# Re-staggering the attention pipeline so that the Q/K projection runs one step ahead of the other stages on the tensor, vector and scalar engines

A Trainium2 kernel in raw Bass, reviewed for correctness before it was run.

## The reference

~~~python
import numpy as np
import jax
import jax.numpy as jnp
def _softmax(x, axis=-1):
    return jax.nn.softmax(x, axis=axis)
def _gelu(x):
    return jax.nn.gelu(x, approximate=True)
def _silu(x):
    return jax.nn.silu(x)
def _sigmoid(x):
    return jax.nn.sigmoid(x)
def _layernorm(x, axis=-1, eps=1e-05):
    m = jnp.mean(x, axis=axis, keepdims=True)
    v = jnp.var(x, axis=axis, keepdims=True)
    return (x - m) / jnp.sqrt(v + eps)
def _scatter_add(tgt, idx, src, axis=0):
    return tgt.at[idx].add(src)
def _segment_sum(src, seg, n):
    return jax.ops.segment_sum(src, seg, n)
kernel_name = 'mk_decoder_postln_d1_seqx_r8_d3d1ed'
def setup_inputs(seed: int=0):
    np.random.seed(seed)
    _w = jnp.asarray
    def _rec_inputs():
        import jax
        import jax.numpy as jnp
        _rk = jax.random.key(seed)
        x = 7.22e-05 + 1 * jax.random.normal(jax.random.fold_in(_rk, 1), (64, 64, 256), jnp.float32)
        _lenS = 64 - jax.random.randint(jax.random.fold_in(_rk, 7), (64,), 0, max(1, 64 // 4) + 1, jnp.int32)
        _lenS2 = 64 - jax.random.randint(jax.random.fold_in(_rk, 8), (64,), 0, max(1, 64 // 4) + 1, jnp.int32)
        _ctx_2048P = jax.random.normal(jax.random.fold_in(_rk, 11), (64, 16, 256), jnp.float32)
        _ctx_2048c = jax.random.dirichlet(jax.random.fold_in(_rk, 511), 0.3 * jnp.ones((16,), jnp.float32), (64, 64))
        _ctx_2048t = jnp.einsum('bsk,bkd->bsd', _ctx_2048c, _ctx_2048P)
        _ctx_2048t = _ctx_2048t * jax.lax.rsqrt(jnp.mean(jnp.square(_ctx_2048t)) + 1e-12) * 0.953939
        ctx_2048 = 4.13588e-05 + 0.999923 * (_ctx_2048t + 0.3 * jax.random.normal(jax.random.fold_in(_rk, 611), (64, 64, 256), jnp.float32))
        return (x, ctx_2048)
    x, ctx_2048 = _rec_inputs()
    def _L0_attn_setup():
        import jax, jax.numpy as jnp
        import numpy as np
        B, S, D, H = (2, 256, 256, 16)
        HD = D // H
        NEG = jnp.float32(-1000000000.0)
        key = jax.random.key(seed)
        ks = jax.random.split(key, 6)
        slopes = np.array([2 ** (-8.0 * (i + 1) / H) for i in range(H)], dtype=np.float32)
        return {'hidden_states': jax.random.normal(ks[0], (B, S, D), jnp.float32), 'qkv_w': jax.random.normal(ks[1], (3 * D, D), jnp.float32) * (1.0 / np.sqrt(D)), 'qkv_b': jax.random.normal(ks[2], (3 * D,), jnp.float32) * 0.01, 'out_w': jax.random.normal(ks[3], (D, D), jnp.float32) * (1.0 / np.sqrt(D)), 'out_b': jax.random.normal(ks[4], (D,), jnp.float32) * 0.01, 'alibi_slopes': jnp.asarray(slopes)}
    _L0_attn_all = _L0_attn_setup()
    _L0_attn_in = {k: v for k, v in _L0_attn_all.items() if k in ('qkv_w', 'qkv_b', 'out_w', 'out_b', 'alibi_slopes')}
    del _L0_attn_all
    def _L0_xattn_setup():
        import jax, jax.numpy as jnp
        import numpy as np
        B, S, DIM, HD = (4, 128, 256, 128)
        H = DIM // HD
        GN_EPS = 0.001
        def _decay_masks(n_heads, seq_len):
            gam = 1.0 - 2.0 ** (-5.0 - jnp.arange(n_heads, dtype=jnp.float32))
            idx = jnp.arange(seq_len, dtype=jnp.float32)
            expo = idx[None, :] - idx[:, None]
            D = jnp.where(expo[None, :, :] <= 0, gam[:, None, None] ** expo[None, :, :], 0.0)
            return D / jnp.sqrt(D.sum(axis=-1))[:, None, :]
        key = jax.random.key(seed)
        ks = jax.random.split(key, 8)
        x = jax.random.normal(ks[0], (B, S, DIM), dtype=jnp.float32)
        k = jax.random.normal(ks[1], (B, S, DIM), dtype=jnp.float32)
        v = jax.random.normal(ks[2], (B, S, DIM), dtype=jnp.float32)
        Wh = jax.random.normal(ks[3], (H, HD, HD), dtype=jnp.float32) / np.sqrt(HD)
        wg_w = jax.random.normal(ks[4], (DIM, DIM), dtype=jnp.float32) / np.sqrt(DIM)
        wo_w = jax.random.normal(ks[5], (DIM, DIM), dtype=jnp.float32) / np.sqrt(DIM)
        gn_gamma = jnp.ones((DIM,), dtype=jnp.float32)
        gn_beta = jnp.zeros((DIM,), dtype=jnp.float32)
        return {'x': x, 'k': k, 'v': v, 'Wh': Wh, 'wg_w': wg_w, 'wo_w': wo_w, 'gn_gamma': gn_gamma, 'gn_beta': gn_beta}
    _L0_xattn_all = _L0_xattn_setup()
    _L0_xattn_in = {k: v for k, v in _L0_xattn_all.items() if k in ('Wh', 'wg_w', 'wo_w', 'gn_gamma', 'gn_beta')}
    del _L0_xattn_all
    def _L0_ffn_setup():
        import jax, jax.numpy as jnp
        import numpy as np
        B, S, H = (2, 64, 256)
        E, I, K = (64, 176, 6)
        NS = 2
        SH_I = I * NS
        key = jax.random.key(seed)
        ks = jax.random.split(key, 6)
        s = 0.02
        return {'hidden_states': jax.random.normal(ks[0], (B, S, H), jnp.float32), 'gate_w': jax.random.normal(ks[1], (E, H), jnp.float32) * s, 'experts_w1': jax.random.normal(ks[2], (E, I, H), jnp.float32) * s, 'experts_w2': jax.random.normal(ks[3], (E, H, I), jnp.float32) * s, 'shared_gate_up': jax.random.normal(ks[4], (2 * SH_I, H), jnp.float32) * s, 'shared_down': jax.random.normal(ks[5], (H, SH_I), jnp.float32) * s}
    _L0_ffn_all = _L0_ffn_setup()
    _L0_ffn_in = {k: v for k, v in _L0_ffn_all.items() if k in ('gate_w', 'experts_w1', 'experts_w2', 'shared_gate_up', 'shared_down')}
    del _L0_ffn_all
    return {'x': x, 'ctx_2048': ctx_2048, 'L0_attn_qkv_w': _L0_attn_in['qkv_w'], 'L0_attn_qkv_b': _L0_attn_in['qkv_b'], 'L0_attn_out_w': _L0_attn_in['out_w'], 'L0_attn_out_b': _L0_attn_in['out_b'], 'L0_attn_alibi_slopes': _L0_attn_in['alibi_slopes'], 'L0_xattn_Wh': _L0_xattn_in['Wh'], 'L0_xattn_wg_w': _L0_xattn_in['wg_w'], 'L0_xattn_wo_w': _L0_xattn_in['wo_w'], 'L0_xattn_gn_gamma': _L0_xattn_in['gn_gamma'], 'L0_xattn_gn_beta': _L0_xattn_in['gn_beta'], 'L0_ffn_gate_w': _L0_ffn_in['gate_w'], 'L0_ffn_experts_w1': _L0_ffn_in['experts_w1'], 'L0_ffn_experts_w2': _L0_ffn_in['experts_w2'], 'L0_ffn_shared_gate_up': _L0_ffn_in['shared_gate_up'], 'L0_ffn_shared_down': _L0_ffn_in['shared_down']}
def reference(x, ctx_2048, L0_attn_qkv_w, L0_attn_qkv_b, L0_attn_out_w, L0_attn_out_b, L0_attn_alibi_slopes, L0_xattn_Wh, L0_xattn_wg_w, L0_xattn_wo_w, L0_xattn_gn_gamma, L0_xattn_gn_beta, L0_ffn_gate_w, L0_ffn_experts_w1, L0_ffn_experts_w2, L0_ffn_shared_gate_up, L0_ffn_shared_down):
    import jax
    import jax.numpy as jnp
    def _L0_attn_ref(hidden_states, qkv_w, qkv_b, out_w, out_b, alibi_slopes):
        import jax, jax.numpy as jnp
        import numpy as np
        B, S, D, H = (2, 256, 256, 16)
        HD = D // H
        NEG = jnp.float32(-1000000000.0)
        b, s, d = hidden_states.shape
        qkv = hidden_states @ qkv_w.T + qkv_b
        q, k, v = jnp.split(qkv, 3, axis=-1)
        q = q.reshape(b, s, H, HD)
        k = k.reshape(b, s, H, HD)
        v = v.reshape(b, s, H, HD)
        scale = 1.0 / np.sqrt(HD)
        scores = jnp.einsum('bqhd,bkhd->bhqk', q, k) * scale
        pos = jnp.arange(s)
        rel = (pos[None, :] - pos[:, None]).astype(jnp.float32)
        bias = alibi_slopes[:, None, None] * rel
        causal = pos[None, :] <= pos[:, None]
        scores = jnp.where(causal[None, None], scores + bias[None], NEG)
        attn = jax.nn.softmax(scores, axis=-1)
        out = jnp.einsum('bhqk,bkhd->bqhd', attn, v).reshape(b, s, d)
        out = out @ out_w.T + out_b
        return out
    def _L0_xattn_ref(x, k, v, Wh, wg_w, wo_w, gn_gamma, gn_beta):
        import jax, jax.numpy as jnp
        import numpy as np
        B, S, DIM, HD = (4, 128, 256, 128)
        H = DIM // HD
        GN_EPS = 0.001
        def _decay_masks(n_heads, seq_len):
            gam = 1.0 - 2.0 ** (-5.0 - jnp.arange(n_heads, dtype=jnp.float32))
            idx = jnp.arange(seq_len, dtype=jnp.float32)
            expo = idx[None, :] - idx[:, None]
            D = jnp.where(expo[None, :, :] <= 0, gam[:, None, None] ** expo[None, :, :], 0.0)
            return D / jnp.sqrt(D.sum(axis=-1))[:, None, :]
        b, s, dim = x.shape
        h, hd, _ = Wh.shape
        xh = x.reshape(b, s, h, hd)
        kh = k.reshape(b, s, h, hd)
        vh = v.reshape(b, s, h, hd)
        Q = jnp.einsum('bshd,hde->bshe', xh, Wh)
        K = jnp.einsum('bshd,hde->bshe', kh, Wh)
        V = jnp.einsum('bshd,hde->bshe', vh, Wh)
        scores = jnp.einsum('bshe,bthe->bhst', Q, K) / jnp.sqrt(jnp.float32(hd))
        Dn = _decay_masks(h, s)
        masked = scores * Dn[None, :, :, :]
        A = jnp.maximum(jnp.abs(masked.sum(axis=0)), 1.0)
        O = jnp.einsum('hst,bthe->bshe', A, V).reshape(b, s, dim)
        mu = O.mean(axis=-1, keepdims=True)
        var = O.var(axis=-1, keepdims=True)
        Y = (O - mu) / jnp.sqrt(var + GN_EPS) * gn_gamma + gn_beta
        W = jax.nn.relu(x @ wg_w)
        return W * Y @ wo_w
    def _L0_ffn_ref(hidden_states, gate_w, experts_w1, experts_w2, shared_gate_up, shared_down):
        import jax, jax.numpy as jnp
        import numpy as np
        B, S, H = (2, 64, 256)
        E, I, K = (64, 176, 6)
        NS = 2
        SH_I = I * NS
        orig_shape = hidden_states.shape
        x = hidden_states.reshape(-1, orig_shape[-1])
        router_logits = x @ gate_w.T
        probs = jax.nn.softmax(router_logits, axis=-1)
        topk_w, topk_idx = jax.lax.top_k(probs, K)
        topk_w = topk_w / jnp.sum(topk_w, axis=-1, keepdims=True)
        combine = jnp.sum(jax.nn.one_hot(topk_idx, E, dtype=x.dtype) * topk_w[..., None], axis=1)
        h = jax.nn.silu(jnp.einsum('th,eih->tei', x, experts_w1))
        y = jnp.einsum('tei,ehi->teh', h, experts_w2)
        routed_out = jnp.einsum('teh,te->th', y, combine)
        gu = x @ shared_gate_up.T
        g, u = jnp.split(gu, 2, axis=-1)
        shared_out = jax.nn.silu(g) * u @ shared_down.T
        return (routed_out + shared_out).reshape(orig_shape)
    x = _layernorm(x + _L0_attn_ref(x, L0_attn_qkv_w, L0_attn_qkv_b, L0_attn_out_w, L0_attn_out_b, L0_attn_alibi_slopes), axis=-1)
    x = _layernorm(x + _L0_xattn_ref(x, ctx_2048, ctx_2048, L0_xattn_Wh, L0_xattn_wg_w, L0_xattn_wo_w, L0_xattn_gn_gamma, L0_xattn_gn_beta), axis=-1)
    x = _layernorm(x + _L0_ffn_ref(x, L0_ffn_gate_w, L0_ffn_experts_w1, L0_ffn_experts_w2, L0_ffn_shared_gate_up, L0_ffn_shared_down), axis=-1)
    return x
_drawn_inputs = setup_inputs
def setup_inputs(seed=0):
    import zlib
    import numpy as np
    out = dict(_drawn_inputs(seed))
    spreads = {'L0_xattn_gn_gamma': (1.0, 0.2), 'L0_xattn_gn_beta': (0.0, 0.1)}
    factors = {'L0_attn_qkv_b': 4.73,
     'L0_attn_out_b': 6.032,
     'L0_ffn_gate_w': 3.251,
     'L0_ffn_experts_w1': 3.101,
     'L0_ffn_experts_w2': 3.077,
     'L0_ffn_shared_gate_up': 2.843,
     'L0_ffn_shared_down': 2.843}
    for name, (base, spread) in spreads.items():
        noise = np.random.default_rng([zlib.crc32(name.encode()), seed]).standard_normal(out[name].shape)
        drawn = base * np.exp(spread * noise) if base else spread * noise
        out[name] = jnp.asarray(drawn.astype(out[name].dtype))
    for name, factor in factors.items():
        out[name] = (out[name] * factor).astype(out[name].dtype)
    return out
~~~

## The kernel before

This version passed the check below.

Parts that the change does not touch are left out, as marked.

~~~python
from contextlib import ExitStack
import math
import numpy as np
import concourse.bass as bass
from concourse import mybir
F32 = mybir.dt.float32
BF16 = mybir.dt.bfloat16
I32 = mybir.dt.int32
U32 = mybir.dt.uint32
ACT = mybir.ActivationFunctionType
ALU = mybir.AluOpType
AX = mybir.AxisListType.X
P = 128
B, S, D = 64, 64, 256
T = B * S
NT = T // P
H, HD = 16, 16
VD = HD + 1
RH = 2
E, I, K = 64, 176, 6
IC = I // 2
SH = 2 * I
SC = 3
SE = (0, P, SH - P)
BLOCKS = T * K // P + E
FILL = 4
BW = BLOCKS + 8
WS1, WS2 = 4, 8
ROW = D + 2 * K
NOWHERE = 1 << 20
SPARE = BLOCKS - 1
HUGE = 3e38
CHOSEN = 1 << 16
ORD = NT + 1
ORDER = [8 * m + 2 * g + par for g in range(4) for m in range(2) for par in range(2)]
LN_EPS, GN_EPS = 1e-5, 1e-3
PAGE = ("need", "start", "filled", "beyond", "taken", "base", "place", "moved", "kept", "top")
PER_TILE = {"pt_ready": 2, "pt_evac": 2, "w1_copied": 4, "w2_copied": 4, "h_ready": 2, "gu_ready": 2, "uplace_done": 2, "page_steps": len(PAGE)}
IM = 128
IR = I - IM
IQ = 64
W1 = 2 * (IM + IQ)
UW = W1 + 2 * D
QUAD_CREDIT = {"ux_evac": 4, "silu_done": 5, "y_evac": 6}
CREDIT = 6
def decoder_layer(nc, a, out):
    listd = nc.dram_tensor("expert_rows", ((BLOCKS + 1) * P, ROW), F32, kind="Internal").ap()
    yd = nc.dram_tensor("expert_results", (T * K, D), F32, kind="Internal").ap()
    with ExitStack() as ctx:
        def sb(name, shape, dt=F32):
            return ctx.enter_context(nc.sbuf_tensor(name, shape, dt))
        sems = {}
        def sem(name):
            if name not in sems:
                sems[name] = ctx.enter_context(nc.semaphore(name))
# ... lines 56 to 68 left out
        def drain(lags, ways, since, until=None):
            deep = -(-max(l for l, _ in lags) // ways) * ways
            for s in range(NT + since, NT + (deep if until is None else until)):
                for l, f in lags:
                    if 0 <= s - l < NT:
                        f((s - l) // ways, (s - l) % ways)
        def tiles(eng, lags, ways=2, until=None):
            deep = -(-max(l for l, _ in lags) // ways) * ways
            for s in range(deep):
# ... lines 78 to 284 left out
        psum = ctx.enter_context(nc.psum_tensor("psum", [P, 8, 512], F32))
# ... lines 286 to 338 left out
        def _(sp):
# ... lines 340 to 355 left out
            def load_b(k, u):
                t = 2 * k + u
                sp.wait_ge(*ev("a_added", t - 2))
                load(sp, cbt[u][:], a["ctx_t"][:, bass.ds(t * P, P)].rearrange("(c p) n -> p c n", p=P), f"cbt_ld{u}")
            tiles(sp, [(0, load_a), (0, fill), (6, load_b)])
            def load_c(k, u):
                t = 4 * k + u
                sp.wait_ge(*ev("zw_ready", t - 4))
                load(sp, cn[u], a["ctx"][rows(t), :], f"cn_ld{u}")
            sp.wait_ge(*ev("s_ready", NT - 1))
            tiles(sp, [(0, load_c)], ways=4)
            prime(sp, "out_st0", "out_st1", "out_st2", "out_st3")
            sp.wait_ge(*ev("zw_ready", NT - 1))
# ... lines 369 to 405 left out
            def load_e(k, u):
                t = 4 * k + u
                sp.wait_ge(*ev("ln3_sum", t - 4))
                load(sp, y6[u].rearrange("p k n -> p (k n)"),
                     yd.rearrange("(t k) n -> t (k n)", k=K)[rows(t), :], f"y6_ld{u}")
            tiles(sp, [(0, load_e)], ways=4)
        @block.tensor
        def _(pe):
            credit(pe, "qk_ready", "v_ready", "s_ready", "pt_ready", "o_ready", "ot_ready", "r_ready",
                   "xbt_ready", "mxt_ready", "a_added", "zw_ready", "co_ready", "ct_ready",
                   "cr_ready", "x2t_ready", "lg_ready", "gu_ready", "rank_ready", "sd_ready",
                   "ux_ready", "h_ready", "y_ready")
            pe.wait_ge(sem("qkv_consts"), n_qkv)
            def project_v(k, u):
                t = 2 * k + u
                pe.wait_ge(*ld("xt_ld", k, u))
                pe.wait_ge(*ev("v_evac", t - 1))
                pe.wait_ge(*ev("ot_evac", t - 3))
                if isinstance(t, int) and t == 1:
# ... lines 425 to 428 left out
                for b in range(2):
                    for c in range(2):
                        for par in range(2):
                            col = 2 * D + par * P
                            q = pe.matmul(ps_v[par * S:(par + 1) * S, b, :], xt[u][:, c, b * S:(b + 1) * S],
                                          wqkv[:, c, col:col + P], start=c == 0, stop=c == 1)
                q.then_inc(sem("v_ready"), 1)
            def project_qk(k, u):
                t = 2 * k + u
                pe.wait_ge(*ev("q_evac", t - 1))
                for m in range(2):
                    for ps, first_col in ((ps_q, 0), (ps_k, D)):
                        for c in range(2):
                            col = first_col + m * P
                            q = pe.matmul(ps[m], wqkv[:, c, col:col + P], xt[u][:, c, :],
                                          start=c == 0, stop=c == 1)
                q.then_inc(sem("qk_ready"), 1)
            def prob_transpose(h):
                def stage(k, u):
                    t = 2 * k + u
                    if h == 0:
                        pe.wait_ge(*ev("exp_done", t))
                    pe.wait_ge(*half("pt_evac", t + h - 1, 1 - h))
                    for g in range(4):
                        g2 = 4 * h + g
# ... lines 454 to 456 left out
                return stage
            def out_project(k, u):
                t = 2 * k + u
                pe.wait_ge(*ev("ot_evac", t))
# ... lines 461 to 464 left out
                q.then_inc(sem("r_ready"), 1)
            def scores(k, u):
                t = 2 * k + u
                pe.wait_ge(*ev("q_evac", t))
                pe.wait_ge(*ev("s_read", t - 1))
                pe.wait_ge(*ev("xbt_evac", t - 5))
                pe.wait_ge(*ev("mxt_evac", t - 6))
                if not isinstance(t, int) or t > 6:
                    pe.wait_ge(*ev("a_kept", t - 7))
                for m in range(2):
                    for g in range(4):
                        for b in range(2):
                            q = pe.matmul(ps_s[b * S:(b + 1) * S, g, m * 2 * S:(m + 1) * 2 * S],
                                          qt[u][32 * g:32 * g + 32, m, b * S:(b + 1) * S],
                                          kt[u][32 * g:32 * g + 32, m, :, b * S:(b + 1) * S],
                                          start=True, stop=True)
                q.then_inc(sem("s_ready"), 1)
            def out_transpose(k, u):
                t = 2 * k + u
                pe.wait_ge(*ev("o_norm", t))
                pe.wait_ge(*clipped("v_evac", t + 2))
                for c in range(2):
                    q = pe.transpose(ps_ot[:, c, :], on[u][:, c * P:(c + 1) * P], ident[:])
                q.then_inc(sem("ot_ready"), 1)
            def attend(k, u):
                t = 2 * k + u
                pe.wait_ge(*ev("pt_evac", t))
                pe.wait_ge(*ev("v_evac", t))
                pe.wait_ge(*ev("o_norm", t - 1))
                for g in range(8):
                    for b in range(2):
                        q = pe.matmul(ps_o[b * S:(b + 1) * S, 2 * VD * g:2 * VD * (g + 1)],
                                      pt[u][:, g, b * S:(b + 1) * S], vbd[u][:, b, 2 * VD * g:2 * VD * (g + 1)],
                                      start=True, stop=True)
                q.then_inc(sem("o_ready"), 1)
            def b_transpose(k, u):
                t = 2 * k + u
                pe.wait_ge(*ev("ln1_done", t))
                pe.wait_ge(*clipped("s_read", t + 4))
                pe.wait_ge(*ev("xbt_evac", t - 1))
                for c in range(2):
                    q = pe.transpose(ps_bt[:, c, :], xb[u][:, c * P:(c + 1) * P], ident[:])
                q.then_inc(sem("xbt_ready"), 1)
            def b_mix(k, u):
                t = 2 * k + u
                pe.wait_ge(*ev("xbt_evac", t))
                pe.wait_ge(*ev("mxt_evac", t - 1))
                if isinstance(t, int) and t == 0:
                    pe.wait_ge(sem("m2_done"), 1)
                for h in range(RH):
                    q = pe.matmul(ps_bm[:, h, :], m2[:, h, :], slot(xtall, t)[:, h, :], start=True, stop=True)
                q.then_inc(sem("mxt_ready"), 1)
            def b_scores(k, u):
                t = 2 * k + u
                pe.wait_ge(*ev("mxt_evac", t))
                pe.wait_ge(*ld("cbt_ld", k, u))
                pe.wait_ge(*clipped("s_read", t + 6))
                pe.wait_ge(*ev("a_kept", t - 1))
                for h in range(RH):
                    for b in range(2):
                        own = slice(b * S, (b + 1) * S)
                        q = pe.matmul(ps_a[own, h, :], cbt[u][:, h, own], mxt[u][:, h, own], start=True, stop=True)
                q.then_inc(sem("a_added"), 1)
            tiles(pe, [(0, project_v), (0, project_qk), (7, b_scores), (5, b_transpose), (1, prob_transpose(0)), (6, b_mix),
                       (3, out_project), (0, scores), (1, prob_transpose(1)), (2, out_transpose), (1, attend)])
            pe.wait_ge(*ev("ln1_sum", NT - 1))
            pe.wait_ge(sem("late_consts"), n_late)
            pe.wait_ge(*ev("a_kept", NT - 1))
            for h in range(RH):
                q = pe.matmul(ps_ad[:, h, :], pair[:], adiag[:, h, :], start=True, stop=True)
            q.then_inc(sem("ad_ready"), 1)
            pe.wait_ge(sem("abd_done"), 2)
            def c_z_gate(k, u):
                t = 4 * k + u
                pe.wait_ge(*ld("cn_ld", k, u))
                pe.wait_ge(*ev("w_evac", t - 1))
                for h in range(RH):
                    q = pe.matmul(ps_z[:, h, :], cn[u][:, h * P:(h + 1) * P], abd[:, h, :], start=True, stop=True)
                for m in range(2):
                    for c in range(2):
                        q = pe.matmul(ps_w[:, m, :], wg[:, c, m * P:(m + 1) * P], slot(xtall, t)[:, c, :],
                                      start=c == 0, stop=c == 1)
                q.then_inc(sem("zw_ready"), 1)
            def c_out(k, u):
                t = 2 * k + u
                pe.wait_ge(*ev("z_evac", t))
                pe.wait_ge(*ev("gn_done", t - 1))
                for h in range(RH):
                    q = pe.matmul(ps_co[:, h * P:(h + 1) * P], zt[u][:, h, :], wh[:, h, :], start=True, stop=True)
                q.then_inc(sem("co_ready"), 1)
            def c_transpose(k, u):
                t = 2 * k + u
                pe.wait_ge(*ev("gn_done", t))
                pe.wait_ge(*ev("yt_done", t - 1))
                for c in range(2):
                    q = pe.transpose(ps_ct[:, c, :], ln["gn", u][5][:, c * P:(c + 1) * P], ident[:])
                q.then_inc(sem("ct_ready"), 1)
            def c_project(k, u):
                t = 2 * k + u
                pe.wait_ge(*ev("gt_done", t))
                pe.wait_ge(*ev("xsh_done", t - 4))
                for c in range(2):
                    q = pe.matmul(ps_cr, gt[u][:, c, :], wo[:, c, :], start=c == 0, stop=c == 1)
                q.then_inc(sem("cr_ready"), 1)
            def x2_transpose(k, u):
                t = 4 * k + u
                pe.wait_ge(*ev("ln2_done", t))
                pe.wait_ge(*ev("x2t_evac", t - 1))
                for c in range(2):
                    q = pe.transpose(ps_x2t[:, c, :], row[u][:, c * P:(c + 1) * P], ident[:])
                q.then_inc(sem("x2t_ready"), 1)
            def router(k, u):
                t = 2 * k + u
                pe.wait_ge(*ev("x2t_evac", t))
                pe.wait_ge(*ev("rank_read", t - 1))
                for c in range(2):
                    q = pe.matmul(ps_lg, x2t[u][:, c, :], wgate[:, c, :], start=c == 0, stop=c == 1)
                q.then_inc(sem("lg_ready"), 1)
# ... lines 583 to 604 left out
            def shared_down(k, u):
# ... lines 606 to 611 left out
                q.then_inc(sem("sd_ready"), 1)
            tiles(pe, [(0, c_z_gate), (4, two(ranks)), (2, two(c_project)), (3, x2_transpose), (0, two(c_out)),
                       (1, two(c_transpose)), (3, two(router)), (4, two(but_last(shared_up(0)))), (5, two(shared_down)),
                       (4, two(but_last(shared_up(1))))], 4, until=4)
# ... lines 616 to 636 left out
                pe.wait_ge(*quad("y_evac", q - 1))
                pe.wait_ge(*ev("w2_copied", q))
                for v in range(4):
                    pe.matmul(ps_uy[:, v, :], uhm[:, 4 * u + v, :], uw[:, 4 * u + v, 2 * (IM + IQ) + D:UW],
                              start=True, stop=False)
                for v in range(4):
                    own = slice(v % 2 * IQ, v % 2 * IQ + IR)
                    m = pe.matmul(ps_uy[:, v, :], uhr[own, 2 * u + v // 2, :], uw[own, 4 * u + v, 2 * (IM + IQ):2 * (IM + IQ) + D],
                                  start=False, stop=True)
                m.then_inc(sem("y_ready"), 1)
            def b_up(k, u):
                q = 2 * k + u
                pe.wait_ge(*quad("ux_evac", q))
                pe.wait_ge(*quad("silu_done", q - 1))
                pe.wait_ge(*ev("w1_copied", q))
                for j in range(2):
                    for c in range(2):
                        for h in range(2):
                            v = 2 * j + h
                            m = pe.matmul(ps_hr[h * IQ:(h + 1) * IQ, j * P:(j + 1) * P],
                                          uw[:, 4 * u + v, c * (IM + IQ) + IM:(c + 1) * (IM + IQ)],
                                          uxt[:, 8 * u + 2 * v + c, :], start=c == 0, stop=c == 1)
                m.then_inc(sem("h_ready"), 1)
                for v in range(4):
                    for c in range(2):
                        m = pe.matmul(ps_hm[:, v * P:(v + 1) * P], uw[:, 4 * u + v, c * (IM + IQ):c * (IM + IQ) + IM],
                                      uxt[:, 8 * u + 2 * v + c, :], start=c == 0, stop=c == 1)
                m.then_inc(sem("h_ready"), 1)
            def b_x_t(k, u):
                q = 2 * k + u
                pe.wait_ge(sem(f"ur_ld{u}"), 64 * (k + 1))
                pe.wait_ge(*quad("ux_evac", q - 1))
                for v in range(4):
                    for c in range(2):
                        m = pe.transpose(ps_ux[:, v // 2, (2 * (v % 2) + c) * P:(2 * (v % 2) + c + 1) * P],
                                         ur[:, 4 * u + v, c * P:(c + 1) * P], ident[:])
                m.then_inc(sem("ux_ready"), 1)
            quads(pe, [(1, b_x_t), (4, b_down), (2, b_up)])
        @block.scalar
        def _(act):
            load_consts(act, "qkv_consts", qkv_consts[1:])
            load_consts(act, "bias_consts", bias_consts)
            act.preload_act_table(ACT.Exp)
            credit(act, "v_evac", "ln1_done", "gn_done", "ln2_done", "ln3_done", "q_evac", "exp_done", "pt_evac", "ot_evac", "xbt_evac", "z_evac", "w_evac", "yt_done",
                   "x2t_evac", "lg_evac", "ntop_done", "wexp_done", "tope_done", "th_done",
                   "silu_done", "y_evac")
            act.wait_ge(sem("qkv_consts"), n_qkv)
            act.activation(bqs[:], bqk[:, 0:2], ACT.Copy, scale=float(HD) ** -0.5).then_inc(sem("bqs_done"), 1)
            act.wait_ge(sem("bqs_done"), 1)
            act.wait_ge(sem("vbd_zeroed"), 6)
            def load_xt(k, u):
                t = 2 * k + u
                if not isinstance(t, int) or t >= 2:
                    act.wait_ge(*ev("qk_ready", t - 2))
                    load(act, xt[u][:], a["x_t"][:, bass.ds(t * P, P)].rearrange("(c p) n -> p c n", p=P), f"xt_ld{u}")
            def norm_apply(name, t, u, src, dst=None):
                act.wait_ge(*ev(name + "_rstd", t))
                _, _, _, _, rs, y = ln[name, u]
                act.activation(y[:] if dst is None else dst, src, ACT.Identity, bias=shift[name, u][1][:],
                               scale=rs[:]).then_inc(sem(name + "_done"), 1)
            def apply1(k, u):
                act.wait_ge(*ev("xb_kept", 2 * k + u - 2))
                act.wait_ge(*ev("xbt_ready", 2 * k + u - 2))
                norm_apply("ln1", 2 * k + u, u, ln["ln1", u][0][:], xb[u][:])
            def q_evac(k, u):
                t = 2 * k + u
                act.wait_ge(*ev("k_evac", t))
                act.wait_ge(*ev("s_ready", t - 2))
                for m in range(2):
                    q = act.activation(qt[u][:, m, :], ps_q[m], ACT.Identity, bias=bqs[:, m:m + 1], scale=float(HD) ** -0.5)
                q.then_inc(sem("q_evac"), 1)
            def exps(k, u):
                t = 2 * k + u
                act.wait_ge(*ev("centred", t))
                act.activation(prob[u][:], prob[u][:], ACT.Exp).then_inc(sem("exp_done"), 1)
            def pt_evac(h):
                def stage(k, u):
                    t = 2 * k + u
                    if h == 0:
                        act.wait_ge(*ev("o_ready", t - 2))
                    act.wait_ge(*half("pt_ready", t, h))
                    act.activation(pt[u][:, 4 * h:4 * h + 4, :], ps_pt, ACT.Copy).then_inc(sem("pt_evac"), 1)
                return stage
            def v_evac(k, u):
                t = 2 * k + u
                act.wait_ge(*ev("v_ready", t))
                act.wait_ge(*ev("o_ready", t - 2))
                if isinstance(t, int) and t == 1:
                    act.wait_ge(sem("first_consts"), n_first)
                    act.wait_ge(sem("m2_ready"), 1)
                    act.activation(m2[:], ps_ot, ACT.Copy).then_inc(sem("m2_done"), 1)
                for par in range(2):
                    own = slice(par * S, (par + 1) * S)
                    q = act.activation(vbd[u][own].rearrange("p b (g a d) -> p b g a d", a=2, d=VD)[:, :, :, par, 0:HD],
                                       ps_v[own].rearrange("p b (g d) -> p b g d", d=HD), ACT.Copy)
                q.then_inc(sem("v_evac"), 1)
            def ot_evac(k, u):
                t = 2 * k + u
                act.wait_ge(*ev("ot_ready", t))
                act.wait_ge(*ev("r_ready", t - 2))
                for c in range(2):
                    q = act.activation(ot[u][:, c, :], ps_ot[:, c, :], ACT.Identity, bias=bv[:, c:c + 1])
                q.then_inc(sem("ot_evac"), 1)
            def xbt_evac(k, u):
                t = 2 * k + u
                act.wait_ge(*ev("xbt_ready", t))
                act.activation(slot(xtall, t), ps_bt, ACT.Copy).then_inc(sem("xbt_evac"), 1)
            tiles(act, [(2, v_evac), (3, exps), (2, q_evac), (7, xbt_evac), (3, pt_evac(0)), (0, load_xt), (6, apply1),
                        (3, pt_evac(1)), (4, ot_evac)])
            act.wait_ge(sem("late_consts"), n_late)
            def z_evac(k, u):
                t = 2 * k + u
                act.wait_ge(*ev("zw_ready", t))
                act.wait_ge(*ev("co_ready", t - 2))
                act.activation(zt[u][:], ps_z, ACT.Copy).then_inc(sem("z_evac"), 1)
            def w_evac(k, u):
                t = 2 * k + u
                act.wait_ge(*ev("zw_ready", t))
                act.wait_ge(*ev("gt_done", t - 2))
                act.activation(wt[u][:], ps_w, ACT.Relu).then_inc(sem("w_evac"), 1)
            def group_apply(k, u):
                t = 2 * k + u
                act.wait_ge(*ev("ct_ready", t - 2))
                act.wait_ge(*ev("pair_done", t))
                act.activation(ln["gn", u][5][:], ps_co, ACT.Identity, bias=pair_sh[u][:, 0:1],
                               scale=pair_rs[u][:, 0:1]).then_inc(sem("gn_done"), 1)
            def apply2(k, u):
                t = 4 * k + u
                act.wait_ge(*ev("scattered", t - 4))
                act.wait_ge(*ev("xsh_done", t - 4))
                act.activation(row[u][:, D + K:ROW], slot(places, t), ACT.Copy)
                act.wait_ge(*ev("pair_done", t + 2))
                own = u % 2
                act.activation(row[u][:, 0:D], ln["ln2", u % 2][0][:], ACT.Identity, bias=pair_sh[own][:, 1:2],
                               scale=pair_rs[own][:, 1:2]).then_inc(sem("ln2_done"), 1)
            def scale_shift(k, u):
                t = 2 * k + u
                act.wait_ge(*ev("ct_ready", t))
                act.wait_ge(*ev("gt_done", t - 2))
                for c in range(2):
                    q = act.activation(yt[u][:, c, :], ps_ct[:, c, :], ACT.Identity, bias=beta[:, c:c + 1],
                                       scale=gamma[:, c:c + 1])
                q.then_inc(sem("yt_done"), 1)
            def x2t_evac(k, u):
                t = 2 * k + u
                act.wait_ge(*ev("x2t_ready", t))
                act.wait_ge(*ev("gu_ready", t - 2))
                act.activation(x2t[u][:], ps_x2t, ACT.Copy).then_inc(sem("x2t_evac"), 1)
            def lg_evac(k, u):
                t = 2 * k + u
                act.wait_ge(*ev("lg_ready", t))
                act.wait_ge(*ev("rest_done", t - 2))
                act.activation(lg[u][:, 0:E], ps_lg, ACT.Copy).then_inc(sem("lg_evac"), 1)
            def top6_negative(k, u):
                t = 2 * k + u
                act.wait_ge(*ev("top_done", t))
                act.wait_ge(*ev("wexp_done", t - 2))
                act.activation(ntop[u][:], top[u][:, 0:1], ACT.Copy, scale=-1.0).then_inc(sem("ntop_done"), 1)
            def w_exp(k, u):
                t = 2 * k + u
                act.wait_ge(*ev("ntop_done", t))
# ... lines 798 to 803 left out
            def th_g(k, u):
# ... lines 805 to 807 left out
                act.activation(th[u], ps_g, ACT.Tanh, scale=0.5).then_inc(sem("th_done"), 1)
            tiles(act, [(3, apply2), (0, two(z_evac)), (1, two(group_apply)), (4, two(top6_negative)), (3, two(x2t_evac)),
                        (4, top6_float), (0, two(w_evac)), (1, two(scale_shift)), (3, two(lg_evac)), (4, two(th_g)),
                        (4, two(w_exp))], ways=4)
# ... lines 812 to 841 left out
            def store_e(k, u):
                t = 4 * k + u
                act.wait_ge(*ev("ln3_done", t))
                act.dma_start(out[rows(t), :], ln["ln3", u][5][:]).then_inc(sem(f"out_st{u}"), 16)
            tiles(act, [(0, apply3), (0, store_e)], ways=4)
            for u in range(4):
                act.wait_ge(sem(f"out_st{u}"), 16 * (NT // 4 + 1))
        @block.gpsimd
        def _(pool):
# ... lines 851 to 874 left out
            def add_bias(k, u):
# ... lines 876 to 878 left out
                pool.tensor_tensor(xnb[u][:], xn[u][:], bout[:], ALU.add).then_inc(sem("xnb_done"), 1)
            tiles(pool, [(0, add_bias), (2, rstd("ln1", 0))])
            pool.wait_ge(sem("filled"), 16 * 2 * NT)
            def pair_rstd(t, u):
# ... lines 883 to 901 left out
            def scatter_end(k, u):
                pool.wait_ge(sem(f"scatter{u}"), 16 * K * (k + 1))
                pool.sem_inc(sem("scattered"), 1)
            tiles(pool, [(1, pair), (5, scatter), (6, scatter_end)], ways=4)
            pool.wait_ge(sem("tables"), 1)
            def scatter_result(k, u):
# ... lines 908 to 915 left out
            pool.drain()
            tiles(pool, [(0, rstd("ln3", 0, 4))], ways=4)
        @block.vector
        def _(dve):
# ... lines 920 to 929 left out
            dve.memset(sdn[0:32, 2, :], 0.0).then_inc(sem("zeroed"), 1)
            credit(dve, "k_evac", "s_read", "max_done", "centred", "rinv_done", "o_norm", "ln1_sum",
                   "ln1_stat", "ln1_mv", "mxt_evac", "gn_stat", "gn_mv", "gt_done",
                   "ln2_sum", "ln2_stat", "ln2_mv", "top_done", "topi_done",
                   "gn_ve", "ln2_ve", "gn_nm", "ln2_nm", "pair_done", "topm_done", "rest_done", "mask_done", "page_steps",
# ... lines 935 to 948 left out
            def norm_mean(name, t, u, ways=2):
# ... lines 950 to 953 left out
                dve.bn_aggr(mv[:], st[:]).then_inc(sem(name + "_mv"), 1)
            def o_inverse(k, u):
                t = 2 * k + u
                dve.wait_ge(*ev("o_ready", t))
                dve.wait_ge(*ev("o_norm", t - 2))
                dve.reciprocal(rinv[u][:], ps_o.rearrange("p (h d) -> p h d", d=VD)[:, :, HD]).then_inc(sem("rinv_done"), 1)
            def o_norm(k, u):
                t = 2 * k + u
                dve.wait_ge(*ev("rinv_done", t))
                dve.wait_ge(*ev("ot_ready", t - 2))
                dve.tensor_tensor(on[u][:].rearrange("p (h d) -> p h d", h=H),
                                  ps_o.rearrange("p (h d) -> p h d", d=VD)[:, :, 0:HD],
                                  rinv[u][:].unsqueeze(2).to_broadcast([P, H, HD]), ALU.mult)\
                   .then_inc(sem("o_norm"), 1)
            def k_evac(k, u):
                t = 2 * k + u
                dve.wait_ge(*ev("qk_ready", t))
                dve.wait_ge(*ev("s_ready", t - 2))
                for m in range(2):
                    q = dve.scalar_tensor_tensor(kt[u][:, m, :, :], ps_k[m].unsqueeze(1).to_broadcast([P, 2, P]),
                                                 bqk[:, 2 + m:3 + m], kpar[:].unsqueeze(2).to_broadcast([P, 2, P]),
                                                 ALU.add, ALU.mult)
                q.then_inc(sem("k_evac"), 1)
            def residual1(k, u):
                t = 2 * k + u
                dve.wait_ge(*ev("r_ready", t))
                dve.wait_ge(*ev("xnb_done", t))
                dve.wait_ge(*ev("ln1_done", t - 2))
                dve.tensor_tensor(ln["ln1", u][0][:], ps_r, xnb[u][:], ALU.add).then_inc(sem("ln1_sum"), 1)
            def sums1(k, u):
                t = 2 * k + u
                dve.wait_ge(*ev("ln1_sum", t))
                norm_sums("ln1", t, u, ln["ln1", u][0][:])
            def mean1(k, u):
                norm_mean("ln1", 2 * k + u, u)
            def softmax(k, u):
                t = 2 * k + u
                dve.wait_ge(*ev("s_ready", t))
                dve.wait_ge(*ev("pt_ready", t - 2))
                dve.tensor_tensor(prob[u][:].rearrange("p (g r) s -> p g (r s)", g=4), ps_s,
                                  bias[:].rearrange("p (g r) s -> p g (r s)", g=4), ALU.add)\
                   .then_inc(sem("s_read"), 1)
                dve.wait_ge(*ev("s_read", t))
                dve.tensor_reduce(mx[u][:], prob[u][:], AX, ALU.max).then_inc(sem("max_done"), 1)
                dve.wait_ge(*ev("max_done", t))
                dve.tensor_tensor(prob[u][:], prob[u][:], mx[u][:].unsqueeze(2).to_broadcast([P, H, S]),
                                  ALU.subtract).then_inc(sem("centred"), 1)
            def keep_x1(k, u):
                t = 2 * k + u
                dve.wait_ge(*ev("ln1_done", t))
                dve.tensor_copy(slot(xall, t), xb[u][:]).then_inc(sem("xb_kept"), 1)
            def mxt_evac(k, u):
                t = 2 * k + u
                dve.wait_ge(*ev("mxt_ready", t))
                dve.wait_ge(*ev("a_added", t - 2))
                dve.tensor_copy(mxt[u][:], ps_bm).then_inc(sem("mxt_evac"), 1)
            def keep_a(k, u):
                t = 2 * k + u
                dve.wait_ge(*ev("a_added", t))
                dve.wait_ge(*ev("a_kept", t - 1))
                if isinstance(t, int) and t == 0:
                    dve.memset(adiag[:], 0.0).then_inc(sem("bias_done"), 1)
                    dve.wait_ge(sem("bias_done"), 2)
                dve.tensor_tensor(adiag[:], adiag[:], ps_a, ALU.add).then_inc(sem("a_kept"), 1)
            tiles(dve, [(0, k_evac), (7, keep_a), (6, mxt_evac), (0, softmax), (3, residual1), (1, o_inverse), (3, sums1), (1, o_norm),
                        (3, mean1), (5, keep_x1)])
            dve.wait_ge(sem("late_consts"), n_late)
            dve.wait_ge(sem("ad_ready"), 1)
            dve.tensor_tensor(araw[:], ps_ad, decay[:], ALU.mult).then_inc(sem("araw_done"), 1)
            dve.wait_ge(sem("araw_done"), 1)
            dve.tensor_scalar(afloor[:], araw[:], 1.0, None, ALU.max).then_inc(sem("araw_done"), 1)
            dve.wait_ge(sem("araw_done"), 2)
            for b in range(2):
                half_ = slice(b * S, (b + 1) * S)
                dve.scalar_tensor_tensor(abd[half_, :, half_], araw[half_, :, :], -1.0, afloor[half_, :, :],
                                         ALU.mult, ALU.max)\
                   .then_inc(sem("abd_done"), 1)
            dve.wait_ge(sem("first_consts"), n_first)
            dve.scalar_tensor_tensor(tri[:], ident[:], float(CHOSEN), tri_f[:], ALU.mult, ALU.add).then_inc(sem("zeroed"), 1)
            dve.memset(fill[:], 0.0)
            dve.memset(kept_pages[:], 0.0)
            dve.memset(ones_f[:], 1.0)
            for u in range(2):
                dve.memset(lg[u][:, E:E + 2], HUGE)
                dve.memset(topm[u][:, K:8], HUGE)
                dve.memset(pair_ve[u][:], 1.0)
                dve.memset(pair_nm[u][:], 0.0)
            dve.memset(pages[1][:], float((E - 1) * P))
            dve.tensor_scalar(current[:], iota_e[:, 0:E], float(P), None, ALU.mult).then_inc(sem("pages_begun"), 1)
            dve.wait_ge(sem("pages_begun"), 1)
            dve.wait_ge(sem("zeroed"), 5)
            def pair_in(name, col, ahead):
                def stage(k, u):
                    t = 4 * k + u
                    own = (u + ahead) % 2
                    mv = ln[name, u % 2][2]
                    dve.wait_ge(*ev(name + "_mv", t))
                    dve.wait_ge(*ev("pair_pow", t + ahead - 2))
                    dve.tensor_scalar(pair_ve[own][:, col:col + 1], mv[:, 1:2], (GN_EPS, LN_EPS)[col], None, ALU.add)\
                       .then_inc(sem(name + "_ve"), 1)
                    dve.wait_ge(*ev("pair_done", t + ahead - 2))
                    dve.tensor_scalar(pair_nm[own][:, col:col + 1], mv[:, 0:1], -1.0, None, ALU.mult)\
                       .then_inc(sem(name + "_nm"), 1)
                return stage
            def pair_product(t, u):
                dve.wait_ge(*clipped("gn_nm", t))
                dve.wait_ge(*ev("ln2_nm", t - 2))
                dve.wait_ge(*ev("pair_pow", t))
                dve.tensor_tensor(pair_sh[u][:], pair_nm[u][:], pair_rs[u][:], ALU.mult).then_inc(sem("pair_done"), 1)
            def pair_shift(k, u):
                pair_product(4 * k + u, u % 2)
            def group_sums(k, u):
                t = 2 * k + u
                dve.wait_ge(*ev("co_ready", t))
                norm_sums("gn", t, u, ps_co)
            def group_mean(k, u):
                norm_mean("gn", 2 * k + u, u)
            def gated(k, u):
                t = 2 * k + u
# ... lines 1073 to 1173 left out
            def add_shared(k, u):
# ... lines 1175 to 1177 left out
                dve.tensor_tensor(slot(xall, t), ps_sd, row[u][:, 0:D], ALU.add).then_inc(sem("xsh_done"), 1)
            tiles(dve, [(1, pair_shift), (6, add_shared), (5, two(shared_gate)), (4, two(page_offsets)),
                        (4, two(page_need)), (4, two(page_start)), (5, two(shared_mul)), (4, two(page_filled)),
                        (4, two(page_beyond)), (4, two(page_taken)), (2, two(residual2)), (4, two(page_base)),
# ... lines 1182 to 1312 left out
            def mean3(k, u):
                norm_mean("ln3", 4 * k + u, u, 4)
            tiles(dve, [(2, sums3), (0, add_slot(0)), (1, add_slot(3)), (2, mean3), (0, add_slot(1)), (1, add_slot(4)),
                        (0, add_slot(2)), (1, add_slot(5))], ways=4)
def _shape_constants():
# ... lines 1318 to 1324 left out
    dec_t = np.tile(dec.transpose(2, 0, 1), (2, 1, 1))
# ... lines 1326 to 1339 left out
def kernel(x, ctx_2048, L0_attn_qkv_w, L0_attn_qkv_b, L0_attn_out_w, L0_attn_out_b, L0_attn_alibi_slopes,
# ... lines 1341 to 1376 left out
    aps = {n: nc.dram_tensor("in_" + n, v.shape, F32, kind="ExternalInput").ap() for n, v in arrays.items()}
    out = nc.dram_tensor("out_rows", (T, D), F32, kind="ExternalOutput").ap()
# ... lines 1379 to 1382 left out
~~~

## The change

The change takes `project_qk` and its K evacuation off the critical path of the first tile loop. They now run one step before the V projection, scores, softmax and everything downstream, whose lags on PE and DVE all grow by one. Within each step the stages are reordered so that softmax and exps come first on their engines. The reload of `xt` now waits for `v_ready`, because `project_v` has become the last reader of a tile's transposed input.

~~~diff
--- before.py
+++ after.py
@@ -524,10 +524,10 @@
                     for b in range(2):
                         own = slice(b * S, (b + 1) * S)
                         q = pe.matmul(ps_a[own, h, :], cbt[u][:, h, own], mxt[u][:, h, own], start=True, stop=True)
                 q.then_inc(sem("a_added"), 1)
-            tiles(pe, [(0, project_v), (0, project_qk), (7, b_scores), (5, b_transpose), (1, prob_transpose(0)), (6, b_mix),
-                       (3, out_project), (0, scores), (1, prob_transpose(1)), (2, out_transpose), (1, attend)])
+            tiles(pe, [(1, project_v), (8, b_scores), (6, b_transpose), (7, b_mix), (2, prob_transpose(0)), (4, out_project),
+                       (1, scores), (2, prob_transpose(1)), (3, out_transpose), (0, project_qk), (2, attend)])
             pe.wait_ge(*ev("ln1_sum", NT - 1))
             pe.wait_ge(sem("late_consts"), n_late)
             pe.wait_ge(*ev("a_kept", NT - 1))
             for h in range(RH):
@@ -686,9 +686,9 @@
             act.wait_ge(sem("vbd_zeroed"), 6)
             def load_xt(k, u):
                 t = 2 * k + u
                 if not isinstance(t, int) or t >= 2:
-                    act.wait_ge(*ev("qk_ready", t - 2))
+                    act.wait_ge(*ev("v_ready", t - 2))
                     load(act, xt[u][:], a["x_t"][:, bass.ds(t * P, P)].rearrange("(c p) n -> p c n", p=P), f"xt_ld{u}")
             def norm_apply(name, t, u, src, dst=None):
                 act.wait_ge(*ev(name + "_rstd", t))
                 _, _, _, _, rs, y = ln[name, u]
@@ -740,9 +740,9 @@
             def xbt_evac(k, u):
                 t = 2 * k + u
                 act.wait_ge(*ev("xbt_ready", t))
                 act.activation(slot(xtall, t), ps_bt, ACT.Copy).then_inc(sem("xbt_evac"), 1)
-            tiles(act, [(2, v_evac), (3, exps), (2, q_evac), (7, xbt_evac), (3, pt_evac(0)), (0, load_xt), (6, apply1),
+            tiles(act, [(3, exps), (2, v_evac), (2, q_evac), (7, xbt_evac), (3, pt_evac(0)), (0, load_xt), (6, apply1),
                         (3, pt_evac(1)), (4, ot_evac)])
             act.wait_ge(sem("late_consts"), n_late)
             def z_evac(k, u):
                 t = 2 * k + u
@@ -1014,10 +1014,10 @@
                 if isinstance(t, int) and t == 0:
                     dve.memset(adiag[:], 0.0).then_inc(sem("bias_done"), 1)
                     dve.wait_ge(sem("bias_done"), 2)
                 dve.tensor_tensor(adiag[:], adiag[:], ps_a, ALU.add).then_inc(sem("a_kept"), 1)
-            tiles(dve, [(0, k_evac), (7, keep_a), (6, mxt_evac), (0, softmax), (3, residual1), (1, o_inverse), (3, sums1), (1, o_norm),
-                        (3, mean1), (5, keep_x1)])
+            tiles(dve, [(1, softmax), (0, k_evac), (4, residual1), (2, o_inverse), (8, keep_a), (4, sums1), (2, o_norm), (7, mxt_evac),
+                        (4, mean1), (6, keep_x1)])
             dve.wait_ge(sem("late_consts"), n_late)
             dve.wait_ge(sem("ad_ready"), 1)
             dve.tensor_tensor(araw[:], ps_ad, decay[:], ALU.mult).then_inc(sem("araw_done"), 1)
             dve.wait_ge(sem("araw_done"), 1)
~~~

## The check

The check is the build for the chip, then a run in the instruction-level simulator with its race detector on. The run must end, and the outputs must be finite and agree with the reference within bounds. The ways it can end:

A. it passes
B. a data race: two accesses to the same memory (SBUF, PSUM or DRAM) that nothing orders, a PSUM bank conflict among them
C. a semaphore race: a wait that different increments can meet, or an increment or clear that is not ordered with a wait and can change what the wait sees
D. deadlock or hang: instructions wait on each other for ever, whether the build finds the cycle, the simulator stops, or the run times out
E. NaN or inf turns up in an output or on the way
F. wrong values: finite, but they differ from the reference by more than the check allows
G. a read of memory that was never written or still holds another tile's data, or an access out of bounds
H. the build refuses the kernel: no space, an operand or instruction that the hardware rules do not allow, or a check of the builder such as low-precision accumulation
I. the chip stops the program with an error

## The review, before the run

**Input tile `xt[u]`, the place that deserves the least trust.** From tile 2 on, the writer is the DMA in `load_xt`, which signals `xt_ld{u}`. The readers are `project_v(t)` and `project_qk(t)`.

The only PE wait on the load is `pe.wait_ge(*ld("xt_ld", k, u))` in `project_v`. Before, `project_v(t)` preceded `project_qk(t)` in the same step and covered both. Now PE step s issues `project_v(s-1)` first and `project_qk(s)` near the end. `project_qk(t)` therefore runs before `project_v(t)`, and its one wait is `ev("q_evac", t - 1)`.

Take t = 2. `load_xt(2)` is issued in ACT step 2, and `q_evac(1)` follows in ACT step 3. That orders the issue of the DMA before the PE read, but not its landing. The Trainium skill's DMA page says data has landed only once the full completion increment has arrived. The preceding `project_v(1)` waits on `xt_ld1`, not on `xt_ld0` at its second load. Nothing orders the DMA write of `xt[0]` with the Q/K matmuls of tile 2.

Tiles 0 and 1 have the same hole, unless their first loads are counted in `qkv_consts`, whose list is not shown. In time the load will often have landed, so values may look right, but a detector working on ordering should object.

**Overwriting `xt[u]`.** `load_xt(t)` now waits on `v_ready(t-2)`. `project_qk(t-2)` precedes `project_v(t-2)` on the in-order PE, so both readers are finished. Safe.

**Wait cycle between DVE and PE.** `scores(t)` waits on `ev("mxt_evac", t - 6)` and, past t = 6, on `a_kept(t-7)`. In the old DVE step t, `keep_a(t-7)` and `mxt_evac(t-6)` came before `softmax(t)`. In the new DVE step t+1, `softmax(t)` is first, and `keep_a(t-7)` and `mxt_evac(t-6)` come later.

At t = 6, `softmax(6)` waits for `s_ready` of tile 6. `scores(6)` waits for `mxt_evac(0)`. `mxt_evac(0)` sits behind `softmax(6)` on the same queue. The credit of 6 does not help, since tile 0 needs a seventh increment. This is a real deadlock in step 7, and `a_kept(0)` repeats it at t = 7. It arises only after the unguarded Q/K reads of the earlier tiles have run.

**Q/K PSUM and `qt`/`kt`.** `project_qk(t)` waits on `q_evac(t-1)`, which itself follows `k_evac(t-1)`, so both readers of `ps_q` and `ps_k` are done. `kt[u]` and `qt[u]` are rewritten only after `s_ready(t-2)`. Safe.

**V and output-transpose PSUM.** `project_v` still waits for `ot_evac(t-3)` and `out_transpose` for `v_evac(t+2)`, and `project_v` and `out_transpose` keep their relative step distance on PE because both moved by one. Safe.

**Scores, `ps_bt`, `ps_bm` and `ps_a`.** `s_read(t+4)` in `b_transpose` and `s_read(t+6)` in `b_scores` still name the latest scores issued earlier on PE. The guards hold. The trouble there is the cycle, not a missing order.

**ACT order.** `exps(s-3)` now precedes `v_evac(s-2)`. It needs `centred(s-3)`, which depends on nothing later in that ACT step. No cycle of its own.

**Counts and trips.** The maximum lag goes from 7 to 8 on PE and DVE. With two ways the prologue depth is 8 in both versions, and each stage still runs once for each of the 32 tiles. Increment totals at the end of the loop are unchanged.

**Shapes, dtypes, numerics.** No operand, slice or arithmetic changes, so a build refusal or a plain numeric error is unlikely.

**Which comes first.** There are two faults. The unordered `xt` read happens by tile 2 at the latest, and the cycle closes only at tile 6. A detector that stops at the offending access reports the race. One that reports only after the run would let the deadlock show first.

Chances: A 2%, B 60%, C 1%, D 31%, E 2%, F 1%, G 2%, H 1%, I 0%.

Forecast: B

## The result

The version failed with a data race.

~~~text
RaceCondition: Single-core race (core 0)
READ(xt0) without proper synchronization with prior op WRITE(xt0) that updates xt_ld0 to 16, but this READ only waited on xt_ld0 >= 0. The prior op is SDMA packets on HWDGE queue of SP (qSPDynamicHW) engines 0,1,2,3,4,5,6,7,8,9,10,11,12,13,14,15 (#1 on engine 0).
Prior Instruction I-53 :  SP DMACopy out=[dt.float32@xt0_set:[[256, 128], [128, 2], [1, 128]]] in=[dt.float32@in_x_t_set:[[4096, 128], [524288, 2], [1, 128]]] queue=qSPDynamicHW mode=Copy oob_is_err=True cce_op=AluOpType.bypass single_packet=False ant_dge_precooked=True  update:S[xt_ld0]+=16
Current Instruction I-875 :  PE Matmult wait:S[q_evac]>=6 out=[dt.float32@psum_set:[[4096, 128], [1, 128]]] in=[dt.float32@xt0_set:[[256, 128], [1, 128]], dt.float32@c_wqkv_set:[[1536, 128], [1, 128]]] start_tensor_calc=True stop_tensor_calc=False tile_size=(128, 128) tile_position=(0, 0) 
~~~

## The repair

A later version passed the same check. Against the failing version:

~~~diff
--- before.py
+++ after.py
@@ -412,35 +412,35 @@
         @block.tensor
         def _(pe):
             credit(pe, "qk_ready", "v_ready", "s_ready", "pt_ready", "o_ready", "ot_ready", "r_ready",
                    "xbt_ready", "mxt_ready", "a_added", "zw_ready", "co_ready", "ct_ready",
                    "cr_ready", "x2t_ready", "lg_ready", "gu_ready", "rank_ready", "sd_ready",
                    "ux_ready", "h_ready", "y_ready")
             pe.wait_ge(sem("qkv_consts"), n_qkv)
             def project_v(k, u):
                 t = 2 * k + u
-                pe.wait_ge(*ld("xt_ld", k, u))
                 pe.wait_ge(*ev("v_evac", t - 1))
                 pe.wait_ge(*ev("ot_evac", t - 3))
                 if isinstance(t, int) and t == 1:
                     pe.wait_ge(sem("first_consts"), n_first)
                     for h in range(RH):
                         m = pe.matmul(ps_ot[:, h, :], wht[:, h, :], wht[:, h, :], start=True, stop=True)
                     m.then_inc(sem("m2_ready"), 1)
                 for b in range(2):
                     for c in range(2):
                         for par in range(2):
                             col = 2 * D + par * P
                             q = pe.matmul(ps_v[par * S:(par + 1) * S, b, :], xt[u][:, c, b * S:(b + 1) * S],
                                           wqkv[:, c, col:col + P], start=c == 0, stop=c == 1)
                 q.then_inc(sem("v_ready"), 1)
             def project_qk(k, u):
                 t = 2 * k + u
+                pe.wait_ge(*ld("xt_ld", k, u))
                 pe.wait_ge(*ev("q_evac", t - 1))
                 for m in range(2):
                     for ps, first_col in ((ps_q, 0), (ps_k, D)):
                         for c in range(2):
                             col = first_col + m * P
                             q = pe.matmul(ps[m], wqkv[:, c, col:col + P], xt[u][:, c, :],
                                           start=c == 0, stop=c == 1)
                 q.then_inc(sem("qk_ready"), 1)
             def prob_transpose(h):
@@ -1009,19 +1009,19 @@
                 dve.tensor_copy(mxt[u][:], ps_bm).then_inc(sem("mxt_evac"), 1)
             def keep_a(k, u):
                 t = 2 * k + u
                 dve.wait_ge(*ev("a_added", t))
                 dve.wait_ge(*ev("a_kept", t - 1))
                 if isinstance(t, int) and t == 0:
                     dve.memset(adiag[:], 0.0).then_inc(sem("bias_done"), 1)
                     dve.wait_ge(sem("bias_done"), 2)
                 dve.tensor_tensor(adiag[:], adiag[:], ps_a, ALU.add).then_inc(sem("a_kept"), 1)
-            tiles(dve, [(1, softmax), (0, k_evac), (4, residual1), (2, o_inverse), (8, keep_a), (4, sums1), (2, o_norm), (7, mxt_evac),
+            tiles(dve, [(1, softmax), (0, k_evac), (4, residual1), (2, o_inverse), (7, keep_a), (4, sums1), (2, o_norm), (6, mxt_evac),
                         (4, mean1), (6, keep_x1)])
             dve.wait_ge(sem("late_consts"), n_late)
             dve.wait_ge(sem("ad_ready"), 1)
             dve.tensor_tensor(araw[:], ps_ad, decay[:], ALU.mult).then_inc(sem("araw_done"), 1)
             dve.wait_ge(sem("araw_done"), 1)
             dve.tensor_scalar(afloor[:], araw[:], 1.0, None, ALU.max).then_inc(sem("araw_done"), 1)
             dve.wait_ge(sem("araw_done"), 2)
             for b in range(2):
                 half_ = slice(b * S, (b + 1) * S)
~~~

## Which parts matter

Each of these was run through the same check:

- only the part of the repair at lines 421 to 421 (from `pe.wait_ge(*ld("xt_ld", k, u))`) of the failing version: failed with a data race, as before
- only the part of the repair at lines 438 to 438 (from `pe.wait_ge(*ev("q_evac", t - 1))`) of the failing version: deadlocked ("DeadlockException: Deadlock detected! / simulate(): machine quiescent with 42 timeline(s) still parked — deadlock: /   core 0 I-1355: parked on DeviceAcquire { device: Engine { engine: PE, component: WAIT_STAGE }, role: OTHER, parts: DeviceParts { mask: 65535, mode: 0 } }")
- only the part of the repair at lines 1018 to 1018 (from `tiles(dve, [(1, softmax), (0, k_evac), (4, residual1), (2, o_inverse),`) of the failing version: failed with a data race, as before
- the repair without its part at lines 421 to 421 (from `pe.wait_ge(*ld("xt_ld", k, u))`) of the failing version: passed the check
- the repair without its part at lines 438 to 438 (from `pe.wait_ge(*ev("q_evac", t - 1))`) of the failing version: failed with a data race, as before
- the repair without its part at lines 1018 to 1018 (from `tiles(dve, [(1, softmax), (0, k_evac), (4, residual1), (2, o_inverse),`) of the failing version: deadlocked ("DeadlockException: Deadlock detected! / simulate(): machine quiescent with 42 timeline(s) still parked — deadlock: /   core 0 I-1348: parked on DeviceAcquire { device: Engine { engine: PE, component: WAIT_STAGE }, role: OTHER, parts: DeviceParts { mask: 65535, mode: 0 } }")

## Why

**The race.** Before the change, the loop ran `project_v` and `project_qk` at the same lag, with `project_v` first. The only PE wait on the load, `pe.wait_ge(*ld("xt_ld", k, u))`, sat in `project_v`. `project_qk` reads the same `xt[u]` and was covered because PE starts its matmuls in program order.

The new list has `(1, project_v)` first and `(0, project_qk)` near the end. `project_v(t)` now belongs to step t+1 and `project_qk(t)` to step t, so the Q/K matmuls of every tile come before the wait that names their load. What `project_qk` itself waits for is `pe.wait_ge(*ev("q_evac", t - 1))`, which says nothing of `xt`.

The message fits tile 0. In step 0 only `project_qk(0)` is due on PE. Its wait is for `q_evac` of tile -1, which the credit of 6 meets, and the tool prints `wait:S[q_evac]>=6`. The definition of `ev` is left out, so this count rests on `CREDIT = 6`. The write is an SP DMA that "updates xt_ld0 to 16", which is a first load. ACT's `load_xt` skips t below 2, so the first loads come from elsewhere. The flagged matmul reads `xt0` and `c_wqkv`, with start set and stop clear, as the c = 0 matmul in `project_qk` does. PE had not waited on `xt_ld0`, hence ">= 0". The earlier wait on `qkv_consts` did not order this load.

**A second fault behind it.** The new DVE list puts `softmax` first in a step, with `mxt_evac` at lag 7 and `keep_a` at lag 8, both later in the list. In DVE step 7, `softmax(6)` stands ahead of `mxt_evac(0)`. On PE, `scores(6)` waits for `ev("mxt_evac", 0)` before it signals `s_ready`. So `softmax(6)` waits for `scores(6)`, and `scores(6)` waits for an evacuation queued behind `softmax(6)`. `keep_a(0)` would close the same kind of cycle with `scores(7)`.

**The repair.**
- The added wait on `xt_ld` in `project_qk` removes the race. Alone it turns the failure into a deadlock, and without it the race stays. It is a cure: the first reader now waits for the load's completion.
- The new DVE lags, 7 for `keep_a` and 6 for `mxt_evac`, remove the deadlock. Alone they leave the race, and without them the repaired kernel deadlocks. `mxt_evac(0)` now comes in step 6, ahead of `softmax(6)`. `keep_a(0)` comes in step 7, ahead of `softmax(7)`.
- Deleting the wait in `project_v` cures nothing. The repair passes with that wait kept. Deleting it is safe because `project_qk(t)` waits on the same load earlier in PE order.

The `load_xt` wait on `v_ready` and the new ACT order stay in the passing version, so they are not at fault.

**Not settled.** The race message shows the first load only. By the code, later tiles had the same gap, but no message shows it. The two DVE lags were changed together, so no run shows whether either alone would end the deadlock (not run). The deadlock messages do not name `softmax` or `scores`; that cycle is read from the code.

## On a chip

The race would do harm on a chip whenever the load has not landed: PE would form Q and K from whatever `xt[0]` held, with no error to show it. This rests on the Trainium skill's DMA page, which says data has landed only once the full semaphore increment has arrived, and on the code, where nothing else orders the two. By the code, the wait cycle behind it would hang a chip as well.

## The review in hindsight

The review was right in letter and cause. The deciding step was to ask which PE instruction first reads `xt[u]` after the re-stagger: "`project_qk(t)` therefore runs before `project_v(t)`, and its one wait is `ev("q_evac", t - 1)`." It then separated the order of a DMA's issue from its landing, which closed off the apparent cover from `q_evac(1)`.

It also found the wait cycle behind the race, with the right tiles: `softmax(6)`, `scores(6)`, `mxt_evac(0)`. The runs of the repair's parts agree with this: with only the `xt_ld` wait added the version deadlocks, and with the two DVE lags changed as well it passes. Ranking the race first, because it is met by tile 2 at the latest and the cycle closes only at tile 6, was sound.

One small flaw: it worked the race out at t = 2 and gave tiles 0 and 1 the same hole only on a condition, "unless their first loads are counted in `qkv_consts`". The tool reported the first load of `xt0`, signalled on `xt_ld0`. The SP loads are left out, but `project_v` waited on `ld("xt_ld", k, u)` from k = 0 without exception, which pointed to the first loads signalling the same semaphore. Step 0, where `project_qk(0)` runs with no `project_v` before it, was the simpler case to work out.

## What to carry to other kernels

When stages of a software pipeline are shifted or reordered, list for each loaded buffer every reader on each engine. Check that a wait that covers the load sits in or ahead of the reader that now comes first, because a wait in one stage does not cover a stage that runs ahead of it on the same queue. Then, for each engine's new order, check that no stage waits on a result whose producer needs something queued later on that same engine. One re-stagger can hold both faults; here, curing the first alone exposed the second.
